# A change to a kernel

A Trainium2 kernel in raw Bass. Each change is traced through the code before it is run; then its result is given, and at the end why.

## The inputs

The reference program's inputs, by name, type and shape:

~~~text
x: float32 [32, 64, 256]
ctx_512: float32 [32, 1601, 64]
L0_xattn_Wq: float32 [256, 256]
L0_xattn_Wkv_expand: float32 [512, 64]
L0_xattn_Wout: float32 [256, 256]
L0_attn_Wq: float32 [256, 2048]
L0_attn_Wk: float32 [256, 512]
L0_attn_Wv: float32 [256, 512]
L0_attn_Wo: float32 [2048, 256]
L0_ffn_norm_w: float32 [256]
L0_ffn_w_gv: float32 [2048, 256]
L0_ffn_w_out: float32 [256, 1024]
~~~

## The kernel

This version passes the check below. Parts that the changes do not touch are left out, as marked.

~~~python
from contextlib import ExitStack
import numpy as np
import concourse.bass as bass
from concourse import mybir
F32 = mybir.dt.float32
F32R = mybir.dt.float32r
BF16 = mybir.dt.bfloat16
ALU = mybir.AluOpType
ACT = mybir.ActivationFunctionType
AX = mybir.AxisListType
ADD_ALL = bass.bass_isa.ReduceOp.add
P = 128
BATCH, SQ, D = 32, 64, 256
L = 64
ROWS = BATCH * SQ
TILES = ROWS // P
CT = 4
CHUNKS = TILES // CT
CR = CT * P
CB = CR // SQ
KD = D // P
XH, XD = 16, 16
OCT = 8
HQ = 4
# ... lines 25 to 33 left out
STEP, INV, WORTH = 0, 1, 2
ROUND = 1.5 * 2.0 ** 23
PIECE = 512
U = 4
# ... lines 38 to 40 left out
def build(nc, x, ctxT, x_wqT, x_wkT, x_wvT, x_woutT, a_wq, a_wk, a_wv, a_wo, f_norm, f_wgvT, f_woutT,
          c_ident, c_causal, c_cosq, c_cosk, out):
    es = ExitStack()
    with es:
        def sb(name, shape, dt=F32):
            return es.enter_context(nc.sbuf_tensor(name, shape, dt))
        def sem(name):
            return es.enter_context(nc.semaphore(name))
        xres = sb("xres", [P, TILES, D])
        ident = sb("ident", [P, P])
        ident_bf = sb("ident_bf", [P, P], BF16)
        causal = sb("causal", [P, SQ])
        causal_bf = sb("causal_bf", [P, OCT * SQ], BF16)
        cosq = sb("cosq", [P, SQ])
        cosk = sb("cosk", [P, SQ])
# ... lines 56 to 85 left out
        with ExitStack() as p1:
            def sb1(name, shape, dt=F32):
                return p1.enter_context(nc.sbuf_tensor(name, shape, dt))
            xwq_hi = sb1("xwq_hi", [P, KD, D], F32R)
            xwq_lo = sb1("xwq_lo", [P, KD, D], F32R)
# ... lines 91 to 98 stand in the diff
            xoT = sb1("xoT", [P, KD, P])
        with ExitStack() as p2:
            def sb2(name, shape, dt=F32):
                return p2.enter_context(nc.sbuf_tensor(name, shape, dt))
            kT = sb2("kT", [P, AG, CR])
            v_sb = sb2("v_sb", [P, CT, AG * AD])
            oT_hi = sb2("oT_hi", [P, 2, GH, CR], F32R)
            oT_lo = sb2("oT_lo", [P, 2, GH, CR], F32R)
            norm_w = sb2("norm_w", [P, D])
            uT_sb = sb2("uT_sb", [P, SLOTS, D], BF16)
            rowx = sb2("rowx", [P, 3, TILES])
            rowf = sb2("rowf", [P, U, 4])
        with ExitStack() as p3:
            def sb3(name, shape, dt=F32):
                return p3.enter_context(nc.sbuf_tensor(name, shape, dt))
# ... lines 114 to 117 left out
        psum = es.enter_context(nc.psum_tensor("psum", [P, 8, 512], F32))
        s_x = [sem(f"x_loaded{i}") for i in range(CHUNKS)]
        s_wk = sem("cross_wk_loaded")
        s_ident = sem("identity_loaded")
        s_wq = sem("cross_wq_loaded")
        s_const = sem("constants_loaded")
        s_wv = sem("cross_wv_loaded")
        s_wout = sem("cross_wout_loaded")
        s_ctx = [sem(f"context_loaded{i}") for i in range(2)]
        s_x0 = sem("x_first_half_loaded")
        s_piece = [sem(f"piece_loaded{i}") for i in range(2)]
        s_pieceused = sem("piece_used")
        s_out = sem("output_stored")
# ... lines 131 to 137 stand in the diff
        s_abs = sem("mlp_weights_summed")
        s_tot = sem("mlp_weight_totals")
        s_scale = sem("mlp_weight_scales")
# ... lines 141 to 154 left out
        p1_hi = sem("p1_hT_hi_ready")
        p1_lo = sem("p1_hT_lo_ready")
        p1_q = sem("p1_q_projected")
# ... lines 158 to 165 stand in the diff
        p1_sh = sem("p1_scores_shifted")
        p1_p = sem("p1_probs_ready")
        p1_pT = sem("p1_probs_transposed")
# ... lines 169 to 221 left out
        xwq_raw = pT_sb[:, 0, 0:KD * D].rearrange("p (k n) -> p k n", k=KD)
# ... lines 223 to 228 left out
        def bank(i, n=1):
            return psum[:, i:i + n, :].rearrange("p b n -> p (b n)")
        def f32(ap):
            return ap.bitcast(F32)
        w_slices = [wgv[:, 0, :].bitcast(F32)[:, 0:2 * PIECE],
# ... lines 234 to 236 left out
        def has(c, o):
            return not isinstance(c, int) or 0 <= c * CT + o < TILES
# ... lines 239 to 242 left out
        def o_rows(t, g, s, e):
            rows = t[:, g % 2, :, :].rearrange("p h (s t e q) -> p s e t h q", s=2, t=2, e=2)
# ... lines 245 to 261 left out
        gv_flat = f_wgvT.rearrange("(p k) n -> p (k n)", p=P)
        fo_flat = f_woutT.rearrange("(p k) n -> p (k n)", p=P)
# ... lines 264 to 276 left out
        N_ATT, N_MLP = len(att_pieces), len(mlp_pieces)
        CHUNK_PIECES = N_ATT // CHUNKS
        def transpose(dst, src, idn):
            return nc.tensor.matmul(dst, src, idn, start=True, stop=True, is_transpose=True)
        block = es.enter_context(nc.Block())
        @block.sync
        def _(sp):
            def load_x(c):
                sp.dma_start(xres[:, c * CT:(c + 1) * CT, :],
                             x_d[:, c * CT:(c + 1) * CT, :]).then_inc(s_x[c], 16)
            def load_piece(i):
                if i >= 2:
                    sp.wait_ge(s_pieceused, i - 1)
                dst, src = stage[:, i % 2, :], (att_pieces + mlp_pieces)[i][0]
# ... lines 291 to 326 stand in the diff
            sp.dma_start(norm_w[:, :], f_norm.to_broadcast([P, D])).then_inc(s_norm, 16)
            for it in range(TILES):
                sp.wait_ge(p3_y, it + 1)
                sp.dma_start(out_d[:, bass.ds(it, 1), :], xres[:, bass.ds(it, 1), :]).then_inc(s_out, 16)
# ... lines 331 to 338 stand in the diff
                sl = slice(c * CT, (c + 1) * CT)
                nc.gpsimd.tensor_tensor(rstd[:, use:use + n_uses, sl], veps[:, use:use + n_uses, sl],
                                        power[:, 0:n_uses * CT].rearrange("p (u t) -> p u t", u=n_uses),
                                        ALU.pow).then_inc(s_rstd, 1)
            def split(i):
# ... lines 344 to 347 left out
                nc.gpsimd.tensor_tensor(lo, stage[:, i % 2, :], f32(hi), ALU.subtract).then_inc(s_pieceused, 1)
            for half, (ready, done) in enumerate(((s_mv0, s_rstd0), (s_mv, s_rstd))):
                pool.wait_ge(ready, 1)
                two = slice(2 * half, 2 * half + 2)
                nc.gpsimd.tensor_tensor(rstd[:, 0, two], veps[:, 0, two], power[:, 0:2], ALU.pow).then_inc(done, 1)
            for c in range(CHUNKS):
                for i in range(CHUNK_PIECES):
                    split(c * CHUNK_PIECES + i)
# ... lines 356 to 359 left out
            pool.wait_ge(s_abs, 2 * CHUNKS)
# ... lines 361 to 364 left out
            pool.wait_ge(p1_s, TILES)
            inv_root(1, CHUNKS - 1, 2 * CHUNKS)
            pool.wait_ge(s_scale, 1)
            for i, (src, (dst,), which) in enumerate(mlp_pieces):
                n, b = N_ATT + i, (N_ATT + i) % 2
# ... lines 370 to 374 left out
                nc.gpsimd.tensor_scalar(st, st, -1.0, ROUND, ALU.max, ALU.add).then_inc(s_pq, 1)
                pool.wait_ge(s_pq, 2 * i + 2)
                nc.gpsimd.tensor_scalar(dst, st, -ROUND, None, ALU.add).then_inc(s_pieceused, 1)
            pool.wait_ge(s_norm, 16)
            for t in range(TILES):
# ... lines 380 to 385 left out
                nc.gpsimd.tensor_scalar(ln_sb[:, i, :], xres[:, t, :], mv[:, t, 0:1], rstd[:, 2, t:t + 1],
                                        ALU.subtract, ALU.mult).then_inc(p3_r, 1)
                pool.wait_ge(p3_r, 2 * t + 1)
                nc.gpsimd.tensor_tensor(xres[:, t, :], xres[:, t, :], ln_sb[:, i, :],
# ... lines 390 to 417 stand in the diff
                    act.wait_ge(p1_o, c * CT)
                else:
                    act.wait_ge(s_vone, 2)
                for e in range(2):
                    rows = slice(e * SQ, (e + 1) * SQ)
                    last = nc.scalar.copy(
                        vbd[rows, :, :, e, 0:XD],
                        psum[rows, banks:banks + 2, :].rearrange("p c (b g v) -> p (c b) g v", b=CB // 2, g=OCT))
                last.then_inc(p1_ve, 1)
            def h_front(c):
                act.wait_ge(p1_hT, c + 1)
                nc.scalar.copy(hT_hi[:, :, :], bank(2, 2)).then_inc(p1_hi, 1)
            def h_front_2(c, banks=0):
                act.wait_ge(p2_hT, c + 1)
                nc.scalar.copy(hT_hi[:, :, :], bank(banks, 2)).then_inc(p2_hi, 1)
            def q_front(c):
                act.wait_ge(p1_q, c + 1)
                nc.scalar.mul(qT_sb[:, :], bank(2, 2), XD ** -0.5).then_inc(p1_qe, 1)
            def evacuate_probs(c, o):
                act.wait_ge(p1_pT, c * CT + o + 1)
                nc.scalar.copy(pT_sb[:, o % 2, :], bank(4, 2)).then_inc(p1_pe, 1)
            def evacuate_oT(c, o):
                act.wait_ge(p1_oT, c * CT + o + 1)
                nc.scalar.copy(xoT[:, :, :], psum[:, 7, D:2 * D]).then_inc(p1_oe, 1)
            def phase_1(c, more):
                for j in range(CT):
                    if has(c, j - 2):
                        evacuate_oT(c, j - 2)
                    if has(c, j - 1):
                        evacuate_probs(c, j - 1)
                    act.wait_ge(p1_sh, c * CT + j + 1)
# ... lines 449 to 456 stand in the diff
                    if j == 1 and not more:
                        h_front_2(0, banks=2)
                    if j == 3 and more:
# ... lines 460 to 473 stand in the diff
                            nc.scalar.activation(w, w, ACT.Abs,
                                                 accum_out=wabs[:, i, bass.ds(c, 1)]).then_inc(s_abs, 1)
            def first_h(half, turned, done):
                rows = slice(half * 2 * P, (half + 1) * 2 * P)
                act.wait_ge(turned, 1)
                nc.scalar.copy(hT_hi[:, :, rows], bank(2 + half).rearrange("p (k r) -> p k r", k=KD)).then_inc(done, 1)
            def first_q(half, projected, done):
                rows = slice(half * 2 * P, (half + 1) * 2 * P)
# ... lines 482 to 493 stand in the diff
            phase_1(CHUNKS - 1, False)
            evacuate_probs(CHUNKS - 1, CT - 1)
            evacuate_oT(CHUNKS - 1, CT - 2)
            evacuate_oT(CHUNKS - 1, CT - 1)
            def v_front(c, j):
                act.wait_ge(p2_v, c * CT + j + 1)
                nc.scalar.copy(v_sb[:, j, :], bank(j % 2)).then_inc(p2_ve, 1)
            def evacuate_o(c, g, s, e):
                act.wait_ge(p2_o, (c * AG + g) * 2 + s + 1)
                nc.scalar.copy(o_rows(oT_hi, g, s, e),
                               bank(4 + e).rearrange("p (t h q) -> p t h q", t=2, h=GH)).then_inc(p2_oh, 1)
            def evacuate_yT(c):
                act.wait_ge(p2_y, c + 1)
                nc.scalar.copy(yT_sb[:, :, :], bank(6, 2)).then_inc(p2_ye, 1)
            def round_unit(d):
                act.wait_ge(p3_rf, 3 * d + 2)
                if d == 0:
                    act.wait_ge(s_pieceused, N_ATT + N_MLP)
                else:
                    act.wait_ge(p3_qT, d)
                for i in range(2):
                    t = 2 * d + i
                    nc.scalar.activation(ur_sb[:, i, :], u_sb[:, i, :], ACT.Identity, bias=round_bias[:, 0:1],
                                         scale=rowx[:, INV, t:t + 1]).then_inc(p3_t, 1)
            def evacuate_unit(d):
# ... lines 519 to 522 left out
                nc.scalar.activation(uT_sb[:, t:t + 2, :], bank(unit_banks(d)), ACT.Identity,
                                     bias=unround_bias[:, 0:1]).then_inc(p3_qe, 1)
            def gate(t, h):
# ... lines 526 to 528 left out
                nc.scalar.activation(silu[:, h, :], bank(2 * h), ACT.Silu,
                                     scale=rowx[:, WORTH, t:t + 1]).then_inc(p3_sg, 1)
            def round_hidden(t):
                act.wait_ge(p3_f, 3 * t + 2)
                if t >= 2:
                    act.wait_ge(p3_hT, t - 1)
                nc.scalar.activation(hidr[:, t % 2, :], hid[:, t % 2, :], ACT.Identity,
                                     bias=round_bias[:, 0:1],
                                     scale=rowf[:, t % U, INV:INV + 1]).then_inc(p3_t2, 1)
            def evacuate_hiddenT(t):
                act.wait_ge(p3_hT, t + 1)
                if t >= 2:
                    act.wait_ge(p3_o, t - 1)
                nc.scalar.activation(hidT[:, t % 2, :], bank(4, 2), ACT.Identity,
# ... lines 543 to 555 stand in the diff
                            evacuate_unit(d)
                    for d in range(LATE + 1, UNITS):
                        if j == rounded_at(d):
                            round_unit(d)
            def phase_2(c, first, more):
                for i in range(PAIRS):
# ... lines 562 to 577 left out
                    nc.scalar.copy(pT2[:, i // 2 % 2, :, (i % 2) * P:(i % 2 + 1) * P],
                                   bank(2).rearrange("p (t n) -> p t n", t=CT)
                                   ).then_inc(p2_pe, 1)
                    if i < 2:
                        v_front(c, 2 * i)
                        v_front(c, 2 * i + 1)
# ... lines 584 to 590 left out
                evacuate_o(CHUNKS - 1, AG - 1, j // 2, j % 2)
            nc.scalar.preload_act_table(ACT.Silu)
            phase_3([-1, 0])
# ... lines 594 to 602 stand in the diff
            nc.vector.memset(unround_bias[:, :], -ROUND)
            nc.vector.memset(power[:, :], -0.5).then_inc(s_power, 1)
            nc.vector.memset(vbd[:, :, :, :, :], 0.0).then_inc(s_vone, 1)
            dve.wait_ge(s_vone, 1)
            nc.vector.memset(vbd[0:SQ, :, :, 0, XD:XV], 1.0)
            nc.vector.memset(vbd[SQ:P, :, :, 1, XD:XV], 1.0).then_inc(s_vone, 1)
            def chunk_stats(use, first, n):
# ... lines 610 to 616 left out
                nc.vector.tensor_scalar(veps[:, use, bass.ds(first, CT)], mv_c[:, :, 1],
                                        1.0, EPS, ALU.mult, ALU.add)
                if use == 2:
                    nc.vector.tensor_scalar(veps[:, 3, bass.ds(first, CT)], mv_c[:, :, 1],
                                            1.0 + EPS, EPS * EPS, ALU.mult, ALU.add)
                nc.vector.tensor_scalar(mv[:, bass.ds(first, CT), :], mv_c[:, :, :],
                                        1.0, None, ALU.mult).then_inc(s_mv, 1)
            def normalise(use, it, done):
                for j in range(CT):
                    nc.vector.tensor_scalar(hn[:, j, :], xres[:, it * CT + j, :],
                                            mv[:, it * CT + j, 0:1], rstd[:, use, bass.ds(it * CT + j, 1)],
                                            ALU.subtract, ALU.mult).then_inc(done, 1)
            def per_head(ap, n):
                return ap.unsqueeze(2).to_broadcast([P, ap.shape[1], n])
            def low_half(hi_ready, lo_ready, banks, c):
                dve.wait_ge(hi_ready, c + 1)
                nc.vector.tensor_tensor(hT_lo[:, :, :].rearrange("p k r -> p (k r)"), bank(banks, 2),
                                        f32(hT_hi[:, :, :]).rearrange("p k r -> p (k r)"),
                                        ALU.subtract).then_inc(lo_ready, 1)
            def normalise_o(c, o):
# ... lines 637 to 639 left out
                nc.vector.reciprocal(small[:, 2 + i, :], pv[:, :, XD]).then_inc(p1_rc, 1)
# ... lines 641 to 644 left out
            def add_cross(c, o):
                n = c * CT + o
                dve.wait_ge(p1_y, n + 1)
                nc.vector.tensor_tensor(xres[:, n, :], xres[:, n, :], psum[:, 7, 0:D],
                                        ALU.add).then_inc(p1_x, 1)
# ... lines 650 to 655 left out
            def evacuate_k(c, g, banks=0):
                dve.wait_ge(p2_k, c * AG + g + 1)
                nc.vector.tensor_tensor(kT[:, g, :].rearrange("p (b k) -> p b k", b=CB),
                                        bank(banks + g % 2).rearrange("p (b k) -> p b k", b=CB),
                                        per_batch(cosk), ALU.mult).then_inc(p2_ke, 1)
            def evacuate_q(c, h):
                dve.wait_ge(p2_q, c * AH + h + 1)
                nc.vector.tensor_tensor(qT2[:, h % 2, :, :],
                                        bank(h % 2).rearrange("p (b k) -> p b k", b=CB),
                                        per_batch(cosq), ALU.mult).then_inc(p2_qe, 1)
            def phase_1(c, more):
                first = not has(c, -1)
                for j in range(CT):
# ... lines 669 to 671 left out
                    dve.wait_ge(p1_s, n + 1)
                    nc.vector.tensor_reduce(small[:, i, :], ps, AX.X, ALU.max).then_inc(p1_mx, 1)
                    dve.wait_ge(p1_mx, n + 1)
                    nc.vector.tensor_tensor(s, ps, per_head(small[:, i, :], SQ),
                                            ALU.subtract).then_inc(p1_sh, 1)
# ... lines 677 to 698 left out
            def first_stats(half, loaded, steps, ready):
                two = slice(2 * half, 2 * half + 2)
                dve.wait_ge(loaded, 16)
                for j in (2 * half, 2 * half + 1):
# ... lines 703 to 705 left out
                for j in (2 * half, 2 * half + 1):
                    nc.vector.bn_aggr(mv_c[:, j, :], bn[:, j, :]).then_inc(steps, 2)
                dve.wait_ge(steps, 2 * CT)
                nc.vector.tensor_scalar(veps[:, 0, two], mv_c[:, two, 1], 1.0, EPS, ALU.mult, ALU.add)
                nc.vector.tensor_scalar(mv[:, two, :], mv_c[:, two, :], 1.0, None, ALU.mult).then_inc(ready, 1)
            def first_normalise(half, ready):
                dve.wait_ge(ready, 1)
                for j in (2 * half, 2 * half + 1):
                    nc.vector.tensor_scalar(hn[:, j, :], xres[:, j, :], mv[:, j, 0:1], rstd[:, 0, j:j + 1],
                                            ALU.subtract, ALU.mult).then_inc(p1_hn, 1)
            def first_low(half, hi_ready, lo_ready):
                rows = slice(half * 2 * P, (half + 1) * 2 * P)
                dve.wait_ge(hi_ready, 1)
                nc.vector.tensor_tensor(hT_lo[:, :, rows], bank(2 + half).rearrange("p (k r) -> p k r", k=KD),
                                        f32(hT_hi[:, :, rows]), ALU.subtract).then_inc(lo_ready, 1)
# ... lines 721 to 735 stand in the diff
                                  causal[:, :].unsqueeze(1).to_broadcast([P, OCT, SQ])).then_inc(s_set_dve, 1)
            phase_1(0, True)
            for it in range(1, CHUNKS - 1):
# ... lines 739 to 744 left out
            def o_low(c, g, s, e):
                dve.wait_ge(p2_oh, (c * AG + g) * CT + 2 * s + e + 1)
                nc.vector.tensor_tensor(o_rows(oT_lo, g, s, e),
                                        bank(4 + e).rearrange("p (t h q) -> p t h q", t=2, h=GH),
                                        f32(o_rows(oT_hi, g, s, e)), ALU.subtract).then_inc(p2_ol, 1)
            def weight_scales():
                dve.wait_ge(s_tot, 1)
                nc.vector.tensor_reduce(wmean[:, :], wtot[:, :, :], AX.X, ALU.add).then_inc(s_set_dve, 1)
                dve.wait_ge(s_set_dve, 4)
# ... lines 754 to 756 left out
                last.then_inc(s_set_dve, 1)
                dve.wait_ge(s_set_dve, 5)
                nc.vector.reciprocal(winv[:, :], wscale[:, :]).then_inc(s_scale, 1)
            def update_residual(c):
                dve.wait_ge(p2_yt, c + 1)
                for j in range(CT):
                    n = c * CT + j
                    nc.vector.tensor_tensor(xres[:, n, :], xres[:, n, :],
                                            psum[:, 6 + j // 2, (j % 2) * D:(j % 2 + 1) * D],
                                            ALU.add).then_inc(p2_x, 1)
            def mlp_stats(c):
                dve.wait_ge(p2_x, c * CT + CT)
                nc.vector.memset(carrier[:, 2:3], 0.0)
                chunk_stats(2, c * CT, c + 2 * CHUNKS)
# ... lines 771 to 779 left out
            def unit_factors(d):
                two = slice(2 * d, 2 * d + 2)
                for i in range(2):
                    dve.wait_ge(p3_u, 2 * d + i + 1)
                    nc.vector.tensor_reduce(rowx[:, STEP, 2 * d + i:2 * d + i + 1], u_sb[:, i, :],
                                            AX.X, ALU.max, apply_absolute_value=True).then_inc(p3_um, 1)
# ... lines 786 to 799 left out
            def hidden_max(t):
                dve.wait_ge(p3_h, 2 * t + 2)
                nc.vector.tensor_reduce(rowf[:, t % U, STEP:STEP + 1], hid[:, t % 2, :],
                                        AX.X, ALU.max, apply_absolute_value=True).then_inc(p3_hm, 1)
# ... lines 804 to 812 left out
            def finish(t):
                dve.wait_ge(p3_o, t + 1)
                dve.wait_ge(p3_r, 2 * t + 2)
                dve.wait_ge(p3_f, 3 * t + 3)
                nc.vector.scalar_tensor_tensor(xres[:, t, :], psum[:, 7, 0:D], rowf[:, t % U, WORTH:WORTH + 1],
                                               xres[:, t, :], ALU.mult, ALU.add).then_inc(p3_y, 1)
            def phase_3(part):
                for j in part:
                    if j < TILES:
# ... lines 822 to 831 stand in the diff
                        if j == centred_at(d) + 1:
                            unit_factors(d)
            def phase_2(c, first, more):
                sc = s2_sb.rearrange("p (b k) -> p b k", b=CB)
                ps = bank(3).rearrange("p (b k) -> p b k", b=CB)
                for i in range(PAIRS):
# ... lines 838 to 842 left out
                    nc.vector.tensor_reduce(small[:, 4, 0:CB], ps, AX.X, ALU.max).then_inc(p2_mx, 1)
                    dve.wait_ge(p2_mx, n + 1)
                    nc.vector.tensor_tensor(sc, ps, per_head(small[:, 4, 0:CB], SQ),
                                            ALU.subtract).then_inc(p2_sh, 1)
# ... lines 847 to 855 left out
                    nc.vector.tensor_reduce(small[:, 5, 0:CB], sc, AX.X, ALU.add).then_inc(p2_rs, 1)
                    dve.wait_ge(p2_rs, 2 * n + 1)
                    nc.vector.reciprocal(small[:, 6, 0:CB], small[:, 5, 0:CB]).then_inc(p2_rs, 1)
# ... lines 859 to 908 left out
            for j in range(CT):
                o_low(CHUNKS - 1, AG - 1, j // 2, j % 2)
            phase_3([0])
# ... lines 912 to 919 stand in the diff
                nc.tensor.matmul(dst, w_hi, m_hi, start=k == 0, stop=False)
                nc.tensor.matmul(dst, w_lo, m_hi, start=False, stop=False)
                return nc.tensor.matmul(dst, w_hi, m_lo, start=False, stop=k == nk - 1)
            def transpose_rows(c, banks, normalised, done):
                for j in range(CT):
                    pe.wait_ge(normalised, c * CT + j + 1)
                    for k in range(KD):
                        last = transpose(psum[:, banks + k, j * P:(j + 1) * P], hn[:, j, k * P:(k + 1) * P],
                                         ident[:, :])
                last.then_inc(done, 1)
            def k_front(c, banks=2):
                pe.wait_ge(s_ctx[c % 2], (c // 2 + 1) * 16 * 2)
                for m in range(KD):
                    rows = slice(m * L, (m + 1) * L)
                    last = nc.tensor.matmul(bank(banks + m), xwk[rows, m * P:(m + 1) * P], ctx_c[rows, c % 2, :],
                                            start=True, stop=True)
                last.then_inc(p1_k, 1)
            def v_front(c, banks=2):
                w_par = xwv[:, :].rearrange("p (g e v) -> p e g v", e=2, v=XD)
                for q in range(CB // 2):
                    for r in range(2):
                        b, rows = r * (CB // 2) + q, slice(r * L, (r + 1) * L)
                        for e in range(2):
                            last = nc.tensor.matmul(
                                psum[e * SQ:(e + 1) * SQ, banks + r, q * P:(q + 1) * P],
                                ctx_c[rows, c % 2, b * SQ:(b + 1) * SQ], w_par[rows, e, :, :], start=True, stop=True,
                                skip_group_check=True)
                last.then_inc(p1_v, 1)
            def q_front(c):
# ... lines 949 to 954 left out
                last.then_inc(p1_q, 1)
# ... lines 956 to 1008 left out
            def v_front_2(c, j):
                pe.wait_ge(p2_qe, c * AH + j + 3)
                rs = slice(j * P, (j + 1) * P)
                for k in range(KD):
                    last = three_passes(bank(j % 2), hT_hi[:, k, rs], hT_lo[:, k, rs],
                                        wkv_hi[:, 1, k, :], wkv_lo[:, 1, k, :], k)
                last.then_inc(p2_v, 1)
            def project_q(c, h):
                if h < 2 and c == 0:
                    pe.wait_ge(p1_sh, TILES)
                elif h < 2 or (c == 0 and h in (8, 9)):
                    pe.wait_ge(p2_ke, c * AG + h % 8 + 3)
                elif 4 <= h < 8:
# ... lines 1022 to 1024 left out
                hs = slice(h * AD, (h + 1) * AD)
                for k in range(KD):
                    last = three_passes(bank(h % 2), wq_hi[:, k, hs], wq_lo[:, k, hs],
                                        hT_hi[:, k, :], hT_lo[:, k, :], k)
                last.then_inc(p2_q, 1)
            def phase_1(c, more):
                for j in range(CT):
                    n = c * CT + j
                    if j == 0 and c == 0:
# ... lines 1034 to 1041 stand in the diff
                        rows = slice(r * SQ, (r + 1) * SQ)
                        for e in range(2):
                            nc.tensor.matmul(psum[e * SQ:(e + 1) * SQ, r, :], ident_bf[rows, rows], causal_bf[rows, :],
                                             start=True, stop=False, skip_group_check=True)
                    for m in range(KD):
                        for r in range(2):
                            rows = slice(r * SQ, (r + 1) * SQ)
                            for e in range(2):
                                b = 2 * j + e
# ... lines 1051 to 1059 stand in the diff
                        transpose_probs(c, j - 1)
                    if j == 0 and has(c, -1):
                        v_front(c)
                    if j == 1 and more:
                        pe.wait_ge(p1_ve, c + 1)
                        k_front(c + 1)
                    if j == 2 and more:
                        pe.wait_ge(p1_ke, c + 2)
# ... lines 1068 to 1073 left out
                    if j >= 2 and not more:
                        if j == 2:
                            pe.wait_ge(s_pieceused, N_Q_K_V)
                        k_front_2(0, j - 2, banks=2)
                    if has(c, j - 1):
                        attend(c, j - 1)
# ... lines 1080 to 1086 stand in the diff
                    for k in range(KD):
                        last = transpose(psum[:, 2 + half, k * 2 * P + (j % 2) * P:k * 2 * P + (j % 2 + 1) * P],
                                         hn[:, j, k * P:(k + 1) * P], ident[:, :])
                last.then_inc(done, 1)
            def first_q(half, ready, done):
                rows = slice(half * 2 * P, (half + 1) * 2 * P)
                pe.wait_ge(ready, 1)
                for m in range(KD):
                    ms = slice(m * P, (m + 1) * P)
                    for k in range(KD):
                        last = three_passes(psum[:, 6 + half, m * 2 * P:(m + 1) * 2 * P], xwq_hi[:, k, ms],
                                            xwq_lo[:, k, ms], hT_hi[:, k, rows], hT_lo[:, k, rows], k)
                last.then_inc(done, 1)
# ... lines 1100 to 1107 stand in the diff
            pe.wait_ge(s_set_dve, 3)
            pe.wait_ge(s_wout, 16 * KD)
            pe.wait_ge(s_vone, 2)
# ... lines 1111 to 1121 left out
            def weight_v(c, g, s):
# ... lines 1123 to 1127 left out
                for t in (2 * s, 2 * s + 1):
                    for e in range(2):
                        rows = slice(e * SQ, (e + 1) * SQ)
# ... lines 1131 to 1143 left out
            def transpose_y(c):
                pe.wait_ge(p2_ye, c + 1)
                for j in range(CT):
                    for m in range(KD):
                        last = transpose(psum[:, 6 + j // 2, (j % 2) * D + m * P:(j % 2) * D + (m + 1) * P],
                                         yT_sb[:, m, j * P:(j + 1) * P], ident[:, :])
                last.then_inc(p2_yt, 1)
# ... lines 1151 to 1161 left out
            def gate_value(t, h):
                if h == 0:
                    pe.wait_ge(p3_qe, t // 2 + 1)
                if t >= 1:
                    pe.wait_ge(p3_h, 2 * t + h - 1)
                for b, c0 in ((2 * h, FH), (2 * h + 1, 0)):
                    c0 += h * HALF
                    for k in range(KD):
                        last = nc.tensor.matmul(bank(b), uT_sb[:, t % SLOTS, k * P:(k + 1) * P],
                                                wgv[:, k, c0:c0 + HALF],
                                                start=k == 0, stop=k == KD - 1)
                last.then_inc(p3_gv, 1)
            def transpose_hidden(t):
                pe.wait_ge(p3_t2, t + 1)
                if t >= 1:
                    pe.wait_ge(p3_he, t)
                for k in range(FK):
                    last = transpose(psum[:, 4 + k // 4, (k % 4) * P:(k % 4 + 1) * P],
                                     hidr[:, t % 2, k * P:(k + 1) * P], ident[:, :])
                last.then_inc(p3_hT, 1)
            def down(t):
                pe.wait_ge(p3_he, t + 1)
                if t >= 1:
                    pe.wait_ge(p3_y, t)
                else:
                    pe.wait_ge(p2_x, TILES)
                for k in range(FK):
                    last = nc.tensor.matmul(psum[:, 7, 0:D], hidT[:, t % 2, k * P:(k + 1) * P],
                                            wdown[:, k, :], start=k == 0, stop=k == FK - 1)
# ... lines 1191 to 1204 stand in the diff
            def phase_2(c, first, more):
                for i in range(PAIRS):
                    n = c * PAIRS + i
                    early, late = projected(c, i, first)
                    if first and i == 4:
                        pe.wait_ge(s_pieceused, N_ATT)
# ... lines 1211 to 1213 left out
                    for b in range(CB):
                        for e in range(2):
                            last = nc.tensor.matmul(
                                psum[e * SQ:(e + 1) * SQ, 3, b * SQ:(b + 1) * SQ],
                                qT2[:, e, b, :], kT[:, i // 2, b * SQ:(b + 1) * SQ], start=True, stop=True,
# ... lines 1219 to 1224 left out
                    for b, h in early:
# ... lines 1226 to 1276 left out
                    if i < PAIRS - 1 or more:
                        for b, h in late:
# ... lines 1279 to 1293 left out
            gate_value(0, 1)
            project_o(c, h + 4)
            gate_value(1, 0)
            project_o(c, h + 5)
            gate_value(1, 1)
# ... lines 1299 to 1307 stand in the diff
    keys, parts = np.arange(SQ), np.arange(P)
    causal = np.where(keys[None, :] <= (parts % SQ)[:, None], 0.0, -(2.0 - 2.0 ** -7) * 2.0 ** 127).astype(f32)
    inv = (f32(1.0) / f32(10000.0) ** (np.arange(0, AD, 2, dtype=f32) / f32(AD))).astype(f32)
    freqs = keys.astype(f32)[None, :] * np.concatenate([inv, inv])[:, None]
    cos = np.cos(freqs).astype(f32)
    return {"c_ident": np.eye(P, dtype=f32), "c_causal": causal, "c_cosq": cos,
            "c_cosk": (cos * f32(2.0 * AD ** -0.5)).astype(f32)}
def kernel(x, ctx_512, L0_xattn_Wq, L0_xattn_Wkv_expand, L0_xattn_Wout, L0_attn_Wq, L0_attn_Wk, L0_attn_Wv,
# ... lines 1316 to 1319 left out
    arrays = {
        "x": np.asarray(x).reshape(ROWS, D),
        "ctxT": np.asarray(ctx_512)[:, :SQ].transpose(2, 0, 1).reshape(L, ROWS),
        "x_wqT": np.asarray(L0_xattn_Wq).T,
        "x_wkT": wkv[:D].T,
        "x_wvT": wkv[D:].T,
        "x_woutT": np.asarray(L0_xattn_Wout).T,
# ... lines 1327 to 1342 left out
~~~

## The check

Each version is built for the chip and then run in the instruction-level simulator with its race detector on. The run must end, and the outputs must be finite and agree with the reference within bounds. A version can fail by a data race, a semaphore race, a deadlock, NaN or inf, wrong values, a read of memory that it has not written, or a refusal by the build. The simulator fills memory that was never written with NaN and refuses most reads of bytes that still belong to an earlier tile.

## Change 1, to the kernel above

~~~diff
--- before.py
+++ after.py
@@ -91,8 +91,8 @@
             xwk = sb1("xwk", [P, D])
             xwv = sb1("xwv", [P, D])
             ctx_c = sb1("ctx_c", [P, 2, CR])
-            kbd = sb1("kbd", [P, CB, KD, HQ, SQ])
-            kraw = sb1("kraw", [P, CB, KD, SQ])
+            kbd = sb1("kbd", [P, 2, CB, KD, HQ, SQ])
+            own = sb1("own", [P, HQ])
             xwout = sb1("xwout", [P, KD, D])
             vbd = sb1("vbd", [P, CB, OCT, 2, XV])
             on_sb = sb1("on_sb", [P, 2, D])
@@ -131,7 +131,8 @@
         s_norm = sem("norm_weights_loaded")
         s_fpiece = sem("mlp_slice_loaded")
         s_power = sem("scalars_set")
-        s_kzero = [sem(f"block_diagonal_k_zero{i}") for i in range(2)]
+        s_own = sem("head_rows_marked")
+        s_wqhi = sem("cross_wq_hi_ready")
         s_vone = sem("block_diagonal_v_steps")
         s_set_dve = sem("vector_set_up")
         s_psplit = sem("pool_split_steps")
@@ -158,8 +159,8 @@
         p1_k = sem("p1_k_projected")
         p1_v = sem("p1_v_projected")
         p1_qe = sem("p1_q_in_sbuf")
+        p1_ke0 = sem("p1_first_half_k_in_sbuf")
         p1_ke = sem("p1_k_in_sbuf")
-        p1_kbd = [sem(f"p1_block_diagonal_k_ready{i}") for i in range(2)]
         p1_ve = sem("p1_v_in_sbuf")
         p1_s = sem("p1_scores_ready")
         p1_mx = sem("p1_max_ready")
@@ -291,36 +292,51 @@
                 if len(src.shape) == 3:
                     dst = dst.rearrange("p (k n) -> p k n", k=src.shape[1])
                 sp.dma_start(dst, src).then_inc(s_piece[i % 2], 16)
-            def spread_k(c, half):
-                bs = slice(half * CB // 2, (half + 1) * CB // 2)
-                for h in range(OCT):
-                    rows = slice(h * XD, (h + 1) * XD)
-                    sp.dma_start(kbd[rows, bs, :, h % HQ, :], kraw[rows, bs, :, :]).then_inc(p1_kbd[half], 16)
+            def load_ctx(c):
+                if c >= 2:
+                    sp.wait_ge(p1_v, c - 1)
+                for r in range(2):
+                    sp.dma_start(ctx_c[r * L:(r + 1) * L, c % 2, :], ctxT[:, c * CR:(c + 1) * CR]).then_inc(s_ctx[c % 2], 16)
+            def load_slices(c):
+                sp.wait_ge(p1_s, 1)
+                if c >= 1:
+                    sp.wait_ge(s_abs, c * 2)
+                for w, flat in zip(w_slices, (gv_flat, fo_flat)):
+                    n = w.shape[1]
+                    sp.dma_start(w, flat[:, c * n:(c + 1) * n]).then_inc(s_fpiece, 16)
             sp.dma_start(xres[:, 0:2, :], x_d[:, 0:2, :]).then_inc(s_x0, 16)
             sp.dma_start(xwq_raw, k_on_p(x_wqT)).then_inc(s_wq, 16)
             sp.dma_start(xres[:, 2:CT, :], x_d[:, 2:CT, :]).then_inc(s_x[0], 16)
+            sp.wait_ge(s_ident, 16)
+            for dst, src in ((causal, c_causal), (cosq, c_cosq), (cosk, c_cosk)):
+                sp.dma_start(dst[:, :], src).then_inc(s_const, 16)
+            for h in range(2):
+                for m in range(KD):
+                    sp.dma_start(xwv[h * L:(h + 1) * L, :].rearrange("p (r m c) -> p m r c", r=2, m=KD)[:, m, :, :],
+                                 x_wvT[:, m * P:(m + 1) * P].rearrange("l (r c) -> l r c", r=2)).then_inc(s_wv, 16)
             load_x(1)
+            load_ctx(1)
             load_piece(0)
             load_piece(1)
-            sp.wait_ge(p1_ke, 1)
-            for half in range(2):
-                sp.wait_ge(s_kzero[half], 1)
-                spread_k(0, half)
-            for c in range(2, CHUNKS):
-                load_x(c)
+            for m in range(KD):
+                sp.dma_start(xwout[m * SQ:(m + 1) * SQ, :, :],
+                             x_woutT.rearrange("(m r c) n -> m c r n", r=2, m=KD)[m]).then_inc(s_wout, 16)
+            load_slices(0)
+            load_x(2)
             for i in range(2, CHUNK_PIECES):
                 load_piece(i)
-            for c in range(1, CHUNKS):
-                sp.wait_ge(p1_ke, c + 1)
-                sp.wait_ge(p1_s, c * CT - 2)
-                spread_k(c, 0)
-                first = c * CHUNK_PIECES
-                load_piece(first)
-                load_piece(first + 1)
-                sp.wait_ge(p1_s, c * CT)
-                spread_k(c, 1)
-                for i in range(first + 2, first + CHUNK_PIECES):
-                    load_piece(i)
+            load_ctx(2)
+            load_x(3)
+            load_slices(1)
+            for i in range(CHUNK_PIECES, CHUNK_PIECES + 3):
+                load_piece(i)
+            load_ctx(3)
+            load_slices(2)
+            for i in range(CHUNK_PIECES + 3, 2 * CHUNK_PIECES + 3):
+                load_piece(i)
+            load_slices(3)
+            for i in range(2 * CHUNK_PIECES + 3, N_ATT):
+                load_piece(i)
             for i in range(N_ATT, N_ATT + N_MLP):
                 load_piece(i)
             sp.wait_ge(p1_x, TILES)
@@ -331,8 +347,6 @@
             sp.wait_ge(s_out, 16 * TILES)
         @block.gpsimd
         def _(pool):
-            for half in range(2):
-                nc.gpsimd.memset(kbd[:, half * CB // 2:(half + 1) * CB // 2, :, :, :], 0.0).then_inc(s_kzero[half], 1)
             pool.wait_ge(s_power, 1)
             def inv_root(use, c, ready, n_uses=1):
                 pool.wait_ge(s_mv, ready)
@@ -390,28 +404,22 @@
                                         ALU.add).then_inc(p3_r, 1)
         @block.scalar
         def _(act):
-            def load_ctx(c):
-                for r in range(2):
-                    act.dma_start(ctx_c[r * L:(r + 1) * L, c % 2, :], ctxT[:, c * CR:(c + 1) * CR]).then_inc(s_ctx[c % 2], 16)
-            load_ctx(0)
+            for r in range(2):
+                act.dma_start(ctx_c[r * L:(r + 1) * L, 0, :], ctxT[:, 0:CR]).then_inc(s_ctx[0], 16)
             for r in range(2):
                 act.dma_start(xwk[r * L:(r + 1) * L, :], x_wkT).then_inc(s_wk, 16)
             act.dma_start(ident[:, :], c_ident).then_inc(s_ident, 16)
-            for h in range(2):
-                for m in range(KD):
-                    act.dma_start(xwv[h * L:(h + 1) * L, :].rearrange("p (r m c) -> p m r c", r=2, m=KD)[:, m, :, :],
-                                  x_wvT[:, m * P:(m + 1) * P].rearrange("l (r c) -> l r c", r=2)).then_inc(s_wv, 16)
-            for dst, src in ((causal, c_causal), (cosq, c_cosq), (cosk, c_cosk)):
-                act.dma_start(dst[:, :], src).then_inc(s_const, 16)
-            for m in range(KD):
-                act.dma_start(xwout[m * SQ:(m + 1) * SQ, :, :],
-                              x_woutT.rearrange("(m r c) n -> m c r n", r=2, m=KD)[m]).then_inc(s_wout, 16)
-            load_ctx(1)
             nc.scalar.preload_act_table(ACT.Exp)
-            def k_front(c, banks=2):
+            def k_heads(c, banks, bs, heads):
+                for h in heads:
+                    last = nc.scalar.activation(
+                        kbd[:, c % 2, bs, :, h, :].rearrange("p b m k -> p m b k"),
+                        bank(banks, 2).rearrange("p (m b k) -> p m b k", m=KD, b=CB)[:, :, bs, :],
+                        ACT.Identity, scale=own[:, h:h + 1])
+                return last
+            def k_front(c):
                 act.wait_ge(p1_k, c + 1)
-                nc.scalar.copy(kraw[:, :, :, :].rearrange("p b m k -> p m b k"),
-                               bank(banks, 2).rearrange("p (m b k) -> p m b k", m=KD, b=CB)).then_inc(p1_ke, 1)
+                k_heads(c, 2, slice(0, CB), range(HQ)).then_inc(p1_ke, 1)
             def v_front(c, banks=2):
                 act.wait_ge(p1_v, c + 1)
                 if has(c, -1):
@@ -449,8 +457,6 @@
                     nc.scalar.activation(sc_sb[:, j % 2, :], sc_sb[:, j % 2, :],
                                          ACT.Exp).then_inc(p1_p, 1)
                     if j == 1 and more:
-                        for half in range(2):
-                            act.wait_ge(p1_kbd[half], (c + 1) * OCT * 16)
                         k_front(c + 1)
                     if j == 2 and more:
                         h_front(c + 1)
@@ -460,14 +466,6 @@
                         q_front(c + 1)
                     if j == 0 and has(c, -1):
                         v_front(c)
-                    if j == 0 and c + 2 < CHUNKS:
-                        load_ctx(c + 2)
-                    if j == 0:
-                        if has(c, -1):
-                            act.wait_ge(s_abs, c * 2)
-                        for w, flat in zip(w_slices, (gv_flat, fo_flat)):
-                            n = w.shape[1]
-                            act.dma_start(w, flat[:, bass.ds(c * n, n)]).then_inc(s_fpiece, 16)
                     if j == 2:
                         act.wait_ge(s_fpiece, c * 32 + 32)
                         for i, w in enumerate(w_slices):
@@ -482,12 +480,19 @@
                 act.wait_ge(projected, 1)
                 nc.scalar.mul(qT1[:, :, rows], bank(6 + half).rearrange("p (m r) -> p m r", m=KD),
                               XD ** -0.5).then_inc(done, 1)
-            k_front(0, banks=0)
+            act.wait_ge(s_wq, 16)
+            nc.scalar.copy(xwq_hi[:, :, :], xwq_raw).then_inc(s_wqhi, 1)
+            act.wait_ge(s_own, 1)
+            act.wait_ge(p1_k, 1)
+            early, late = slice(0, CB // 2), slice(CB // 2, CB)
+            k_heads(0, 4, early, (0, 1))
             first_h(0, p1_hT0, p1_hi0)
             first_h(1, p1_hT, p1_hi)
+            k_heads(0, 4, early, (2, 3)).then_inc(p1_ke0, 1)
             first_q(0, p1_q0, p1_qe0)
-            v_front(0, banks=4)
             first_q(1, p1_q, p1_qe)
+            k_heads(0, 4, late, range(HQ)).then_inc(p1_ke, 1)
+            v_front(0, banks=2)
             phase_1(0, True)
             for it in range(1, CHUNKS - 1):
                 phase_1(it, True)
@@ -543,13 +548,14 @@
                                      bias=unround_bias[:, 0:1]).then_inc(p3_he, 1)
             def phase_3(part):
                 for j in part:
-                    if j >= 1:
+                    if 1 <= j < TILES:
+                        round_hidden(j - 1)
+                    if j >= 2:
+                        evacuate_hiddenT(j - 2)
+                    if j == TILES:
                         round_hidden(j - 1)
                     if j + 1 < TILES:
                         gate(j + 1, 0)
-                    if j >= 1:
-                        evacuate_hiddenT(j - 1)
-                    if j + 1 < TILES:
                         gate(j + 1, 1)
                     for d in range(LATE, UNITS):
                         if j == turned_at(d):
@@ -594,9 +600,8 @@
             round_hidden(0)
             evacuate_yT(CHUNKS - 1)
             gate(2, 0)
-            evacuate_hiddenT(0)
             gate(2, 1)
-            phase_3(range(2, TILES + 1))
+            phase_3(range(2, TILES + 2))
         @block.vector
         def _(dve):
             nc.vector.memset(round_bias[:, :], ROUND)
@@ -721,15 +726,15 @@
             first_stats(0, s_x0, s_stat0, s_mv0)
             first_stats(1, s_x[0], s_stat, s_mv)
             first_normalise(0, s_rstd0)
+            dve.wait_ge(s_ident, 16)
+            nc.vector.tensor_reduce(own[:, :], ident[:, :].rearrange("p (m h d) -> p h m d", m=KD, h=HQ),
+                                    AX.XY, ALU.add).then_inc(s_own, 1)
+            dve.wait_ge(s_wqhi, 1)
+            nc.vector.tensor_tensor(xwq_lo[:, :, :], xwq_raw, f32(xwq_hi[:, :, :]),
+                                    ALU.subtract).then_inc(s_set_dve, 2)
             first_normalise(1, s_rstd)
-            dve.wait_ge(s_wq, 16)
-            nc.vector.tensor_copy(xwq_hi[:, :, :], xwq_raw).then_inc(s_set_dve, 1)
-            dve.wait_ge(s_set_dve, 1)
-            nc.vector.tensor_tensor(xwq_lo[:, :, :], xwq_raw, f32(xwq_hi[:, :, :]),
-                                    ALU.subtract).then_inc(s_set_dve, 1)
             first_low(0, p1_hi0, p1_lo0)
             first_low(1, p1_hi, p1_lo)
-            dve.wait_ge(s_ident, 16)
             nc.vector.tensor_copy(ident_bf[:, :], ident[:, :])
             dve.wait_ge(s_const, 16 * 3)
             nc.vector.tensor_copy(causal_bf[:, :].rearrange("p (h k) -> p h k", h=OCT),
@@ -822,10 +827,12 @@
                         hidden(j, 0)
                         hidden(j, 1)
                         hidden_max(j)
-                    if j >= 2:
-                        finish(j - 2)
+                    if j >= 3:
+                        finish(j - 3)
                     if j < TILES:
                         hidden_factors(j)
+                    if j == 3:
+                        mlp_stats(CHUNKS - 1)
                     for d in range(LATE + 2, UNITS):
                         if j == centred_at(d):
                             centre_unit(d)
@@ -912,8 +919,7 @@
             unit_factors(LATE + 1)
             phase_3([1])
             update_residual(CHUNKS - 1)
-            mlp_stats(CHUNKS - 1)
-            phase_3(range(2, TILES + 2))
+            phase_3(range(2, TILES + 3))
         @block.tensor
         def _(pe):
             def three_passes(dst, w_hi, w_lo, m_hi, m_lo, k, nk=KD):
@@ -1034,8 +1040,10 @@
                         pe.wait_ge(p1_qe0, 1)
                     elif j == 0 or (j == 2 and c == 0):
                         pe.wait_ge(p1_qe, c + 1)
-                    if j % 2 == 0:
-                        pe.wait_ge(p1_kbd[j // 2], (c + 1) * OCT * 16)
+                    if j == 0 and c == 0:
+                        pe.wait_ge(p1_ke0, 1)
+                    elif j == 0 or (j == 2 and c == 0):
+                        pe.wait_ge(p1_ke, c + 1)
                     if has(c, j - 1):
                         pe.wait_ge(p1_sh, n)
                     for r in range(2):
@@ -1051,9 +1059,12 @@
                                 last = nc.tensor.matmul(
                                     psum[e * SQ:(e + 1) * SQ, r, m * HQ * SQ:(m + 1) * HQ * SQ],
                                     qT1[rows, m, b * SQ:(b + 1) * SQ],
-                                    kbd[rows, b, m, :, :].rearrange("p h k -> p (h k)"), start=False, stop=True,
+                                    kbd[rows, c % 2, b, m, :, :].rearrange("p h k -> p (h k)"), start=False, stop=True,
                                     skip_group_check=True)
                     last.then_inc(p1_s, 1)
+                    if c == 0 and j == 0:
+                        pe.wait_ge(s_wv, 16 * 2 * KD)
+                        v_front(0, banks=2)
                     if has(c, j - 2):
                         transpose_o(c, j - 2)
                     if has(c, j - 1):
@@ -1080,7 +1091,7 @@
                     if has(c, j - 2):
                         project(c, j - 2)
             pe.wait_ge(s_wk, 16 * 2)
-            k_front(0, banks=0)
+            k_front(0, banks=4)
             def first_rows(half, done):
                 for j in (2 * half, 2 * half + 1):
                     pe.wait_ge(p1_hn, j + 1)
@@ -1100,8 +1111,6 @@
             pe.wait_ge(s_ident, 16)
             first_rows(0, p1_hT0)
             first_rows(1, p1_hT)
-            pe.wait_ge(s_wv, 16 * 2 * KD)
-            v_front(0, banks=4)
             pe.wait_ge(s_set_dve, 2)
             first_q(0, p1_lo0, p1_q0)
             first_q(1, p1_lo, p1_q)
@@ -1191,14 +1200,14 @@
                 last.then_inc(p3_o, 1)
             def phase_3(part):
                 for j in part:
-                    if j >= 2:
-                        down(j - 2)
                     if j + 1 < TILES:
                         gate_value(j + 1, 0)
-                    if 1 <= j <= TILES:
+                        gate_value(j + 1, 1)
+                    if j < TILES:
                         transpose_hidden(j - 1)
-                    if j + 1 < TILES:
-                        gate_value(j + 1, 1)
+                    down(j - 2)
+                    if j == TILES:
+                        transpose_hidden(j - 1)
                     for d in range(LATE, UNITS):
                         if j == turned_at(d):
                             turn_unit(d)
@@ -1299,9 +1308,9 @@
             project_o(c, h + 6)
             project_o(c, h + 7)
             gate_value(2, 0)
+            gate_value(2, 1)
+            transpose_y(c)
             transpose_hidden(0)
-            transpose_y(c)
-            gate_value(2, 1)
             phase_3(range(2, TILES + 2))
 def _constants():
     f32 = np.float32
~~~

### Trace

1. Hunks, in order.
   - p1 buffers: `kbd` gains a slot dimension of 2, `kraw` goes, `own` [P,4] arrives.
   - Semaphores: `s_kzero` and `p1_kbd` go; `s_own`, `s_wqhi`, `p1_ke0` arrive.
   - SP queue: `spread_k` goes. Constants, `xwv`, `xwout`, `ctx_c` 1 to 3 and the MLP slices move there from ACT, and pieces are regrouped.
   - Pool: the `kbd` memsets go.
   - ACT: `k_heads` writes `kbd` from PSUM with scale `own`. `xwq_hi` is made on ACT. First k is in banks 4-5, first v in banks 2-3.
   - DVE: `own` by reduction, and `xwq_lo` adds 2 to `s_set_dve`.
   - PE: `p1_ke0`/`p1_ke` waits, first v after the first scores.
   - Phase 3: ACT, DVE and PE reordered, `finish` one trip later, `mlp_stats(3)` at j=3.

2. Space. `kbd` was 8·2·4·64·4 = 16384 B and is 32768 B. `kraw` frees 4096 and `own` adds 16, so p1 grows by 12304 B. Region p2 shares the space, since each ExitStack closes. Its printed tensors with GH=4 give kT 8192, v_sb 8192, oT pair 32768 and norm_w 1024, about 50 KB before `uT_sb`. Printed p1 is now near 57 KB, so the peak may rise by only a few KB. The other allocations are left out, so no total can be formed.

3. Does the shift make a p2 write land on live p1 data? `kT` still covers only the weights and `ctx_c`, whose offsets precede `kbd`. `v_sb` begins within `ctx_c` and runs into `kbd` slot 0. Its ACT write waits `p2_v`, from PE matmuls behind all phase 1 scores; matmuls complete in order. `oT_hi` waits `p2_o`, later still. `norm_w` follows `sp.wait_ge(p1_x, TILES)`. Closed for these.

4. Does `own` hold the mask? `ident` viewed as (m=2, h=4, d=16), summed over m and d, gives 1 at [p,h] when p//16 is h or h+4. The removed DMA copied rows h·16..h·16+15 into head `h % HQ`, the same mask. Other rows become 0·k = 0, with k finite, so no memset is needed. The reduce waits `s_ident` 16, and ACT waits `s_own` 1. The scale is a legal [P,1] fp32 operand; the output has three free dims.

5. Chunk 0 k. PE `k_front(0, banks=4)` fills banks 4 and 5. ACT writes batches 0-3, heads 0,1 then 2,3, and increments `p1_ke0`. Scores j=0,1 use b=2j+e, that is 0..3. Batches 4-7 give `p1_ke`=1, and j=2 waits `p1_ke` ≥ 1. Could `transpose_probs(0,0)`, writing banks 4-5, meet the late read? It depends on probabilities made by ACT's Exp, queued after the late `k_heads` in a strict FIFO.

6. Slots. In phase 1 c, j=1, ACT writes slot (c+1)%2 after `p1_sh` ≥ 4c+2, beyond every score read of chunk c-1. `p1_ke` becomes c+2, and the next chunk's j=0 waits exactly that. For c=2 this is slot 1, with value 4, and chunk 3 waits 4.

7. First v in banks 2-3: these held hT. `first_q` on PE waits `p1_lo0` and `p1_lo`, incremented by DVE after its subtract, which itself waited for ACT's copy. Both readers are finished. ACT `v_front(0, banks=2)` waits `p1_v` 1. PE reaches it with `p1_qe0` and `p1_ke0`, both issued earlier on ACT. `k_front(1)` waits `p1_ve` 1 before taking bank 2. No cycle and no bank clash.

8. `xwq`: ACT waits `s_wq`, copies, increments `s_wqhi`; DVE waits that, subtracts, adds 2. With the causal copy `s_set_dve` is 3, matching PE's waits of 2 and 3 and the later 4 and 5. `xwq_raw` sits in `pT_sb` slot 0, first rewritten after `p1_pT`, which follows these PE waits.

9. SP queue for deadlock. Before its first `p1_s` wait SP has issued x0, `xwq_raw`, x1, ctx1, pieces 0-1, constants, `xwv` and `xwout`, all that the first score needs from SP. `load_slices(0)` then starts. Pieces up to the end of chunk 0 wait directly only for Pool splits. `load_ctx(2)` waits `p1_v` 1 and `load_slices(1)` waits `s_abs` 2, both produced in phase 1 chunk 0. `load_ctx(3)` waits `p1_v` 2, and slices 2 and 3 wait `s_abs` 4 and 6. Pool's `inv_root` in the chunk loop is left out; the statistics for chunk c+1 need x(c+1), and x3 is issued before slices 1. No printed cycle.

10. Shared counters: `s_ctx[0]` goes from 32 to 64 only after `p1_v` 1, behind the PE wait on 32. `s_fpiece` rises for c only after `s_abs` 2c, behind ACT's previous wait. Neither wait can be met by a different load.

11. Phase 3 start. PE does `gate_value(2,1)`, waiting `p3_h` ≥ 4, before `transpose_y`. DVE performs `phase_3([1])` before `update_residual(3)`, so 4 arrives without `p2_yt`. ACT does `evacuate_yT` before `gate(2,0)`, and PE finished `project_o` earlier. Then `transpose_hidden(0)` has `round_hidden(0)` available.

12. Middle trip j=8. PE gates 9 need hidden 8. `transpose_hidden(7)` needs ACT `round_hidden(7)` and `evacuate_hiddenT(6)`. `down(6)` needs `p3_y` ≥ 6, meaning `finish(5)`, done on DVE at j=8 from PE's `down(5)` at j=7. ACT `evacuate_hiddenT(6)` needs transpose 6 at PE j=7. No cycle. `rowf` slot 8%4: `finish(4)` read it at DVE j=7, before `hidden_max(8)`. The `hid` slot was read by `round_hidden(6)`, ahead of `gate(8)`. Banks 4-5 are held by `p3_he`, bank 7 by `p3_y`.

13. Last trips. PE j=16 does `down(14)` then transpose 15; j=17 does `down(15)`. ACT j=16 evacuates 14 and rounds 15; j=17 evacuates 15. DVE j=18 finishes 15. Each tile occurs once.

14. `mlp_stats(3)` at j=3 follows `finish(0)`. Does `finish(0)`, waiting `p3_r` 2, need chunk 3's rstd? That would deadlock if Pool computed it before t=0. The deciding Pool lines and `centred_at` are left out. Tile 0's printed Pool operations read only `rstd[:, 2, 0:1]`, so no printed need exists. Tile 12's gate is at j=11, leaving room for a later centring. `finish(12)` comes at j=15, well after the statistics.

15. Weighing. No fault follows from a printed line. The residual risks are the unseen SBUF total and the unseen placement of chunk 3's rstd. The riskiest new access is PE's first v into banks 2-3, closed by `pe.wait_ge(ready, 1)` on `p1_lo` in `first_q`. The forecast is a pass.

Verdict before the run: it passes the check (chance of passing: 80 in 100).

### Result

The version passed the check. It also gave the right result on a Trainium2 chip.

## Why change 1 passed

A near version failed with a data race:

~~~text
PsumBankConflict: PSUM bank conflict (core 0): PE WRITE(psum) and the earlier Activation READ(psum) both use PSUM bank 0, partitions 0-31, and nothing orders them: the earlier instruction is Activation instruction #18 and engine PE is only synchronized with Activation instructions through #13.
Prior Instruction I-482 : ACT Activation out=[dt.float32@kbd_set+2240:[[8192, 128], [256, 2], [512, 4], [1, 64]]] in=[dt.float32@psum_set+256:[[4096, 128], [512, 2], [1, 256]], 0, dt.float32@own_set+3:[[4, 128], [1, 1]], 0] func=ActivationFunctionType.Identity  update:S[p1_k_in_sbuf]++1
[cut]
~~~

From that version to this one:

~~~diff
--- before.py
+++ after.py
@@ -486,12 +486,12 @@
             act.wait_ge(p1_k, 1)
             early, late = slice(0, CB // 2), slice(CB // 2, CB)
-            k_heads(0, 0, early, (0, 1))
+            k_heads(0, 4, early, (0, 1))
             first_h(0, p1_hT0, p1_hi0)
             first_h(1, p1_hT, p1_hi)
-            k_heads(0, 0, early, (2, 3)).then_inc(p1_ke0, 1)
+            k_heads(0, 4, early, (2, 3)).then_inc(p1_ke0, 1)
             first_q(0, p1_q0, p1_qe0)
             first_q(1, p1_q, p1_qe)
-            k_heads(0, 0, late, range(HQ)).then_inc(p1_ke, 1)
-            v_front(0, banks=4)
+            k_heads(0, 4, late, range(HQ)).then_inc(p1_ke, 1)
+            v_front(0, banks=2)
             phase_1(0, True)
             for it in range(1, CHUNKS - 1):
@@ -1065,5 +1065,5 @@
                     if c == 0 and j == 0:
                         pe.wait_ge(s_wv, 16 * 2 * KD)
-                        v_front(0, banks=4)
+                        v_front(0, banks=2)
                     if has(c, j - 2):
                         transpose_o(c, j - 2)
@@ -1092,5 +1092,5 @@
                         project(c, j - 2)
             pe.wait_ge(s_wk, 16 * 2)
-            k_front(0, banks=0)
+            k_front(0, banks=4)
             def first_rows(half, done):
                 for j in (2 * half, 2 * half + 1):
~~~

The change lets ACT read chunk 0's k straight out of PSUM in three groups, the last (`late`) only after both `first_q` copies. PE scores for j=0 write `psum[..., r, :]`, that is banks 0 and 1, after only `p1_ke0` and `p1_qe0` from ACT, so batches 4-7 may still be unread in PSUM at that moment. What keeps this right is `k_front(0, banks=4)` on PE with `k_heads(0, 4, ...)` on ACT: the late read is in banks 4-5, which the scores do not touch. Banks 4-5 are next written by the probability transposes, which need ACT's Exp, queued behind the late read.

The near version used bank 0. Its message shows an ACT Identity reading `psum_set+256`, two banks by 256 columns (batches 4-7), scaled by `own_set+3`, with update `p1_k_in_sbuf`: the last head of the late group. PE was synchronized only through ACT #13 while this read is #18. The PE write is not named; it is likely the causal or score matmul of j=0. The rule, from the message and the PSUM page, is that two engines on one bank and quadrant must be ordered. First v had to leave banks 4-5 too; `banks=2` is free once `first_q` has waited `p1_lo0` and `p1_lo`.

The trace in hindsight. The forecast was right. Step 5 decides it, naming banks 4 and 5 and the Exp order, though it does not say that j=0 scores may write banks 0-1 before the late read. Step 15 ranks the first v as riskiest; the near run failed at the late k read instead. Steps 2 and 14 rested on left-out lines (SBUF total, `centred_at`, Pool's order); the pass settles both doubts for the build and simulator.

To carry over. When an evacuation from PSUM is split and its last part is delayed behind an earlier release, check which banks the released engine writes next against the banks still to be read.
